# DLRM tower: layer 1 of the previous turn run as one block before the first Gram step, and the row gathers paced by group with a separate semaphore for each group's last gather

A Trainium2 kernel in raw Bass, reviewed for correctness before it was run.

## The reference

~~~python
import numpy as np
import jax
import jax.numpy as jnp
def _softmax(x, axis=-1):
    return jax.nn.softmax(x, axis=axis)
def _gelu(x):
    return jax.nn.gelu(x, approximate=True)
def _silu(x):
    return jax.nn.silu(x)
def _sigmoid(x):
    return jax.nn.sigmoid(x)
def _layernorm(x, axis=-1, eps=1e-05):
    m = jnp.mean(x, axis=axis, keepdims=True)
    v = jnp.var(x, axis=axis, keepdims=True)
    return (x - m) / jnp.sqrt(v + eps)
def _scatter_add(tgt, idx, src, axis=0):
    return tgt.at[idx].add(src)
def _segment_sum(src, seg, n):
    return jax.ops.segment_sum(src, seg, n)
kernel_name = 'mk_dlrm_tower_d1_rec_r8_2a03e6'
def setup_inputs(seed: int=0):
    np.random.seed(seed)
    _w = jnp.asarray
    def _rec_inputs():
        import jax
        import jax.numpy as jnp
        _tk = jax.random.key(seed)
        ids = jnp.stack([jax.random.randint(jax.random.fold_in(_tk, 200 + f), (2048,), 0, v, jnp.int32) for f, v in enumerate([1000, 1000, 125000, 1000, 12500, 1250, 1000, 12500, 1000, 1000, 1250, 1250, 1000, 1000, 1250, 1000, 1250, 1000, 1000, 1250, 1250, 12500, 1250, 1000, 12500, 1000])], axis=1)
        tbl_0 = 0.05 * jax.random.normal(jax.random.fold_in(_tk, 500 + 0), (1000, 128), jnp.float32)
        tbl_1 = 0.05 * jax.random.normal(jax.random.fold_in(_tk, 500 + 1), (1000, 128), jnp.float32)
        tbl_2 = 0.05 * jax.random.normal(jax.random.fold_in(_tk, 500 + 2), (125000, 128), jnp.float32)
        tbl_3 = 0.05 * jax.random.normal(jax.random.fold_in(_tk, 500 + 3), (1000, 128), jnp.float32)
        tbl_4 = 0.05 * jax.random.normal(jax.random.fold_in(_tk, 500 + 4), (12500, 128), jnp.float32)
        tbl_5 = 0.05 * jax.random.normal(jax.random.fold_in(_tk, 500 + 5), (1250, 128), jnp.float32)
        tbl_6 = 0.05 * jax.random.normal(jax.random.fold_in(_tk, 500 + 6), (1000, 128), jnp.float32)
        tbl_7 = 0.05 * jax.random.normal(jax.random.fold_in(_tk, 500 + 7), (12500, 128), jnp.float32)
        tbl_8 = 0.05 * jax.random.normal(jax.random.fold_in(_tk, 500 + 8), (1000, 128), jnp.float32)
        tbl_9 = 0.05 * jax.random.normal(jax.random.fold_in(_tk, 500 + 9), (1000, 128), jnp.float32)
        tbl_10 = 0.05 * jax.random.normal(jax.random.fold_in(_tk, 500 + 10), (1250, 128), jnp.float32)
        tbl_11 = 0.05 * jax.random.normal(jax.random.fold_in(_tk, 500 + 11), (1250, 128), jnp.float32)
        tbl_12 = 0.05 * jax.random.normal(jax.random.fold_in(_tk, 500 + 12), (1000, 128), jnp.float32)
        tbl_13 = 0.05 * jax.random.normal(jax.random.fold_in(_tk, 500 + 13), (1000, 128), jnp.float32)
        tbl_14 = 0.05 * jax.random.normal(jax.random.fold_in(_tk, 500 + 14), (1250, 128), jnp.float32)
        tbl_15 = 0.05 * jax.random.normal(jax.random.fold_in(_tk, 500 + 15), (1000, 128), jnp.float32)
        tbl_16 = 0.05 * jax.random.normal(jax.random.fold_in(_tk, 500 + 16), (1250, 128), jnp.float32)
        tbl_17 = 0.05 * jax.random.normal(jax.random.fold_in(_tk, 500 + 17), (1000, 128), jnp.float32)
        tbl_18 = 0.05 * jax.random.normal(jax.random.fold_in(_tk, 500 + 18), (1000, 128), jnp.float32)
        tbl_19 = 0.05 * jax.random.normal(jax.random.fold_in(_tk, 500 + 19), (1250, 128), jnp.float32)
        tbl_20 = 0.05 * jax.random.normal(jax.random.fold_in(_tk, 500 + 20), (1250, 128), jnp.float32)
        tbl_21 = 0.05 * jax.random.normal(jax.random.fold_in(_tk, 500 + 21), (12500, 128), jnp.float32)
        tbl_22 = 0.05 * jax.random.normal(jax.random.fold_in(_tk, 500 + 22), (1250, 128), jnp.float32)
        tbl_23 = 0.05 * jax.random.normal(jax.random.fold_in(_tk, 500 + 23), (1000, 128), jnp.float32)
        tbl_24 = 0.05 * jax.random.normal(jax.random.fold_in(_tk, 500 + 24), (12500, 128), jnp.float32)
        tbl_25 = 0.05 * jax.random.normal(jax.random.fold_in(_tk, 500 + 25), (1000, 128), jnp.float32)
        _rk = jax.random.fold_in(_tk, 7)
        r_dense_features = 7.22013e-05 + 1.00017 * jax.random.normal(jax.random.fold_in(_rk, 101), (2048, 128), jnp.float32)
        W_top1 = 0.0456912 * jax.random.normal(jax.random.fold_in(_tk, 801), (479, 512), jnp.float32)
        W_top2 = 0.0441942 * jax.random.normal(jax.random.fold_in(_tk, 802), (512, 256), jnp.float32)
        W_top3 = 0.0625 * jax.random.normal(jax.random.fold_in(_tk, 803), (256, 1), jnp.float32)
        b_top1 = jnp.zeros((512,), jnp.float32)
        b_top2 = jnp.zeros((256,), jnp.float32)
        return (r_dense_features, ids, tbl_0, tbl_1, tbl_2, tbl_3, tbl_4, tbl_5, tbl_6, tbl_7, tbl_8, tbl_9, tbl_10, tbl_11, tbl_12, tbl_13, tbl_14, tbl_15, tbl_16, tbl_17, tbl_18, tbl_19, tbl_20, tbl_21, tbl_22, tbl_23, tbl_24, tbl_25, W_top1, b_top1, W_top2, b_top2, W_top3)
    r_dense_features, ids, tbl_0, tbl_1, tbl_2, tbl_3, tbl_4, tbl_5, tbl_6, tbl_7, tbl_8, tbl_9, tbl_10, tbl_11, tbl_12, tbl_13, tbl_14, tbl_15, tbl_16, tbl_17, tbl_18, tbl_19, tbl_20, tbl_21, tbl_22, tbl_23, tbl_24, tbl_25, W_top1, b_top1, W_top2, b_top2, W_top3 = _rec_inputs()
    def _L0_rec_setup():
        import jax, jax.numpy as jnp
        import numpy as np
        FEATURE_NUM = 27
        key = jax.random.key(seed)
        k1, k2 = jax.random.split(key)
        B, N, D = (8192, FEATURE_NUM - 1, 128)
        dense_features = jax.random.normal(k1, (B, D), dtype=jnp.float32)
        sparse_features = jax.random.normal(k2, (B, N, D), dtype=jnp.float32)
        return {'dense_features': dense_features, 'sparse_features': sparse_features}
    _L0_rec_all = _L0_rec_setup()
    _L0_rec_in = {k: v for k, v in _L0_rec_all.items() if k in ()}
    del _L0_rec_all
    return {'r_dense_features': r_dense_features, 'ids': ids, 'tbl_0': tbl_0, 'tbl_1': tbl_1, 'tbl_2': tbl_2, 'tbl_3': tbl_3, 'tbl_4': tbl_4, 'tbl_5': tbl_5, 'tbl_6': tbl_6, 'tbl_7': tbl_7, 'tbl_8': tbl_8, 'tbl_9': tbl_9, 'tbl_10': tbl_10, 'tbl_11': tbl_11, 'tbl_12': tbl_12, 'tbl_13': tbl_13, 'tbl_14': tbl_14, 'tbl_15': tbl_15, 'tbl_16': tbl_16, 'tbl_17': tbl_17, 'tbl_18': tbl_18, 'tbl_19': tbl_19, 'tbl_20': tbl_20, 'tbl_21': tbl_21, 'tbl_22': tbl_22, 'tbl_23': tbl_23, 'tbl_24': tbl_24, 'tbl_25': tbl_25, 'W_top1': W_top1, 'b_top1': b_top1, 'W_top2': W_top2, 'b_top2': b_top2, 'W_top3': W_top3}
def reference(r_dense_features, ids, tbl_0, tbl_1, tbl_2, tbl_3, tbl_4, tbl_5, tbl_6, tbl_7, tbl_8, tbl_9, tbl_10, tbl_11, tbl_12, tbl_13, tbl_14, tbl_15, tbl_16, tbl_17, tbl_18, tbl_19, tbl_20, tbl_21, tbl_22, tbl_23, tbl_24, tbl_25, W_top1, b_top1, W_top2, b_top2, W_top3):
    import jax
    import jax.numpy as jnp
    def _L0_rec_ref(dense_features, sparse_features):
        import jax, jax.numpy as jnp
        import numpy as np
        FEATURE_NUM = 27
        combined = jnp.concatenate([dense_features[:, None, :], sparse_features], axis=1)
        interactions = jnp.einsum('bfd,bgd->bfg', combined, combined)
        iu, ju = jnp.triu_indices(FEATURE_NUM, k=1)
        return interactions[:, iu, ju]
    e = jnp.stack([tbl_0[ids[:, 0]], tbl_1[ids[:, 1]], tbl_2[ids[:, 2]], tbl_3[ids[:, 3]], tbl_4[ids[:, 4]], tbl_5[ids[:, 5]], tbl_6[ids[:, 6]], tbl_7[ids[:, 7]], tbl_8[ids[:, 8]], tbl_9[ids[:, 9]], tbl_10[ids[:, 10]], tbl_11[ids[:, 11]], tbl_12[ids[:, 12]], tbl_13[ids[:, 13]], tbl_14[ids[:, 14]], tbl_15[ids[:, 15]], tbl_16[ids[:, 16]], tbl_17[ids[:, 17]], tbl_18[ids[:, 18]], tbl_19[ids[:, 19]], tbl_20[ids[:, 20]], tbl_21[ids[:, 21]], tbl_22[ids[:, 22]], tbl_23[ids[:, 23]], tbl_24[ids[:, 24]], tbl_25[ids[:, 25]]], axis=1)
    z = _L0_rec_ref(r_dense_features, e)
    z = z.reshape(z.shape[0], -1)
    h = jnp.concatenate([z, r_dense_features], axis=1)
    h = jnp.maximum(h @ W_top1 + b_top1, 0.0)
    h = jnp.maximum(h @ W_top2 + b_top2, 0.0)
    y = h @ W_top3
    return y
_drawn_inputs = setup_inputs
def setup_inputs(seed=0):
    import zlib
    import numpy as np
    out = dict(_drawn_inputs(seed))
    spreads = {'b_top1': (0.0, 0.1), 'b_top2': (0.0, 0.1)}
    factors = {}
    for name, (base, spread) in spreads.items():
        noise = np.random.default_rng([zlib.crc32(name.encode()), seed]).standard_normal(out[name].shape)
        drawn = base * np.exp(spread * noise) if base else spread * noise
        out[name] = jnp.asarray(drawn.astype(out[name].dtype))
    for name, factor in factors.items():
        out[name] = (out[name] * factor).astype(out[name].dtype)
    return out
~~~

## The kernel before

This version passed the check below.

~~~python
import concourse.bass as bass
from concourse import mybir
from contextlib import ExitStack
NUM_HOT = 13
def dlrm_tower(nc, ids, dense, tables, ident, hot_ids, hot_tables, hot_rows, w1, b1, w2, b2, w3, out):
    fp32 = mybir.dt.float32
    fp32r = mybir.dt.float32r
    i16 = mybir.dt.int16
    i32 = mybir.dt.int32
    ALU = mybir.AluOpType
    ACT = mybir.ActivationFunctionType
    P = 128
    TILES = ids.shape[1]
    TURNS = TILES // 2
    NC = len(tables)
    NH = len(hot_tables)
    NR = NC + 1
    NF = NR + NH
    D = dense.shape[2]
    NJ = NF - 1
    HALF_K = 16
    SB = 2 * P
    HP_ROWS, HC = hot_rows.shape
    SLOTS = 3
    AHEAD = 4
    N1, N2 = w1.shape[1], w2.shape[1]
    C1, C2 = N1 // P, N2 // P
    PIECES, FILL = pair_pieces(NF)
    ZC = len(FILL)
    ZP = max(FILL)
    MOVED = 16 * len(PIECES)
    RELUS = C1 + C2
    GROUPS = [list(range(g, min(g + 4, NR))) for g in range(0, NR, 4)]
    NG = len(GROUPS)
    IDS_A = SLOTS
    HOT = [list(range(f, min(f + 2, NH))) for f in range(0, NH, 2)]
    assert NG == 4 and len(HOT) == 7 and C1 == 4 and C2 == 2
    TILE0 = [("hot", 0), ("hot", 1), ("rows", 0, 0), ("hot", 2), ("rows", 0, 1), ("rows", 0, 2), ("hot", 3),
             ("rows", 0, 3), ("hot", 4), ("hot", 5), ("hot", 6)]
    TILE1 = [("rows", 1, g) for g in range(NG)]
    UNITS = TILE0 + TILE1
    U = len(UNITS)
    BANKS = 3
    assert U % BANKS == 0
    STEPS = (TILE0[:7] + [("round_pairs",)] + TILE0[7:] + [("layer", "1a"), ("gram", 0)] + TILE1[:1]
             + [("layer", "1b")] + TILE1[1:3] + [("dense",)] + TILE1[3:] + [("layer", "2"), ("gram", 1), ("layer", "3")])
    ctx = ExitStack()
    with ctx:
        def sb(name, shape, dt=fp32):
            return ctx.enter_context(nc.sbuf_tensor(name, shape, dt))
        def sem(name):
            return ctx.enter_context(nc.semaphore(name))
        base = nc.sbuf_base
        lows = sb("lows", [P, NH * HC * D + (ZC + 1) * N1])
        hot_raw = lows[:, 0:NH * HC * D].rearrange("p (f c d) -> p f c d", f=NH, c=HC)
        w1_raw = lows[:, NH * HC * D:].rearrange("p (c n) -> p c n", n=N1)
        at = (base + 31) // 32 * 32
        hot_lo = nc.alloc_sbuf_tensor_at("hot_lo", [P, NH, HC, D], fp32r, offset=at)
        w1_lo = nc.alloc_sbuf_tensor_at("w1_lo", [P, ZC + 1, N1], fp32r, offset=at + NH * HC * D * 4)
        idx = sb("idx", [P, TILES, NC], i32)
        rows = sb("rows", [P, NR, D])
        feats = sb("feats", [D, 2, P, NF])
        dense_hi = sb("dense_hi", [D, SB], fp32r)
        dense_lo = sb("dense_lo", [D, SB], fp32r)
        gram = sb("gram", [P, NJ * P])
        pairs = sb("pairs", [P, ZC, SB])
        pairs_lo = pairs[:, :, :].bitcast(fp32r)
        pairs_hi = sb("pairs_hi", [P, ZC, SB], fp32r)
        h1 = sb("h1", [P, C1, SB])
        h2 = h1[:, 0:C2, :]
        ident_sb = sb("ident_sb", [P, P])
        w1_hi = sb("w1_hi", [P, ZC + 1, N1], fp32r)
        w2_sb = sb("w2_sb", [P, C1, N2])
        w3_sb = sb("w3_sb", [P, C2])
        b1_sb = sb("b1_sb", [P, C1])
        b2_sb = sb("b2_sb", [P, C2])
        hot_hi = sb("hot_hi", [P, NH, HC, D], fp32r)
        onehot = [sb(f"onehot{n}", [P, HC, SB], fp32r) for n in range(SLOTS)]
        hot_rows_sb = sb("hot_rows_sb", [P, HC])
        ids_b = sb("ids_b", [P, NH, SB], i16)
        y = gram[64:65, 0:TURNS * SB]
        psum = ctx.enter_context(nc.psum_tensor("psum", [P, 8, 512], fp32))
        FP, ROWS_P, GP, HP = (0, 1, 2), 3, (4, 5), (6, 7)
        LAST = (HP[0], FP[0], HP[1], FP[1])
        idx_in = sem("idx_in")
        dense_in = [sem(f"dense_in{t}") for t in range(2)]
        gathered = [[sem(f"gathered{t}_{g}") for g in range(NG)] for t in range(2)]
        raw_in = [sem(f"raw_in{f}") for f in range(NH)]
        ids_in = [sem(f"ids_in{n}") for n in range(2)]
        hot_rows_in = sem("hot_rows_in")
        ident_in = sem("ident_in")
        weights_in = sem("weights_in")
        raw_w1_in = sem("raw_w1_in")
        w1_rounded = sem("w1_rounded")
        w1_split = sem("w1_split")
        zeroed = sem("zeroed")
        pairs_rounded = sem("pairs_rounded")
        pairs_split = sem("pairs_split")
        dense_rounded = sem("dense_rounded")
        dense_split = sem("dense_split")
        hot_rounded = sem("hot_rounded")
        hot_split = sem("hot_split")
        row_numbers = sem("row_numbers")
        compared = sem("compared")
        hot_done = sem("hot_done")
        rows_done = sem("rows_done")
        feats_out = sem("feats_out")
        gram_done = [sem(f"gram_done{h}") for h in range(2)]
        gram_out = [sem(f"gram_out{h}") for h in range(2)]
        pairs_in = [sem(f"pairs_in{t}") for t in range(2)]
        mlp_a = sem("mlp_a")
        mlp_b = sem("mlp_b")
        relu_out = sem("relu_out")
        y_out = sem("y_out")
        stored = sem("stored")
        block = ctx.enter_context(nc.Block())
        def place(*unit):
            n = UNITS.index(unit)
            return n, FP[n % BANKS]
        def wait_feats(eng, s, *unit):
            eng.wait_ge(feats_out, U * s + place(*unit)[0] + 1)
        def wait_rows(eng, s, t, g):
            eng.wait_ge(rows_done, 2 * NG * s + NG * t + g + 1)
        def wait_rows_free(eng, s, t, g):
            if t == 1:
                wait_rows(eng, s, 0, g)
            elif s > 0:
                wait_rows(eng, s - 1, 1, g)
        def copy_gram(eng, copy, h, s, t, first):
            dst = gram[0:NJ, :].rearrange("i (j q h k) -> i j q h k", j=NJ, q=4, h=2)
            if t == 1:
                eng.wait_ge(pairs_in[0], MOVED * (s + 1))
            elif not first:
                eng.wait_ge(pairs_in[1], MOVED * s)
            eng.wait_ge(gram_done[h], 2 * s + t + 1)
            for q in range(4):
                copy(dst[:, :, q, h, :],
                     psum[32 * q:32 * q + NJ, GP[h], 0:HALF_K * NJ].rearrange(
                         "i (k j) -> i j k", j=NJ)).then_inc(gram_out[h], 1)
        def move_pairs(eng, t, pieces):
            for c, p0, n, j0, w in pieces:
                eng.dma_start(pairs[p0:p0 + n * w, c, t * P:(t + 1) * P],
                              gram[0:n, (j0 - 1) * P:(j0 - 1 + w) * P].rearrange(
                                  "i (j b) -> i j b", j=w)).then_inc(pairs_in[t], 16)
        LAST_HERE = PIECES[0::2]
        LAST_ACT = PIECES[1::2]
        @block.sync
        def _(sp):
            def load_ids(s, part):
                a, b = ((0, IDS_A), (IDS_A, NH))[part]
                if s > 0:
                    sp.wait_ge(compared, NH * (s - 1) + b)
                sp.dma_start(ids_b[:, a:b, :].rearrange("p f b -> p (f b)"),
                             hot_ids[s:s + 1, a * SB:b * SB].to_broadcast([P, (b - a) * SB])).then_inc(
                                 ids_in[part], 16)
            def load_dense(s, t):
                wait_rows_free(sp, s, t, 0)
                sp.dma_start(rows[:, 0, :], dense[2 * s + t, :, :]).then_inc(dense_in[t], 16)
            def wait_gram(s, t):
                if s == 0 and t == 0:
                    sp.wait_ge(zeroed, 1)
                elif t == 0:
                    sp.wait_ge(mlp_b, 2 * s - 1)
                for h in range(2):
                    sp.wait_ge(gram_out[h], 4 * (2 * s + t + 1))
            def load_table(f):
                src = hot_tables[f].rearrange("(p c) d -> p c d", c=HC)
                for a, b in ((0, 112), (112, HP_ROWS)):
                    sp.dma_start(hot_raw[a:b, f, :, :], src[a:b, :, :]).then_inc(raw_in[f], 16)
            sp.dma_start(hot_rows_sb[0:HP_ROWS, :], hot_rows).then_inc(hot_rows_in, 16)
            sp.dma_start(idx[:, :, :], ids).then_inc(idx_in, 16)
            sp.dma_start(ident_sb[:, :], ident).then_inc(ident_in, 16)
            load_ids(0, 0)
            load_table(0)
            load_table(1)
            load_table(2)
            load_dense(0, 0)
            load_table(3)
            load_ids(0, 1)
            for f in range(4, NH):
                load_table(f)
            sp.dma_start(w1_raw, w1.rearrange("(c p) n -> p c n", p=P)).then_inc(raw_w1_in, 16)
            sp.dma_start(w2_sb[:, :, :], w2.rearrange("(c p) n -> p c n", p=P)).then_inc(weights_in, 16)
            sp.dma_start(w3_sb[:, :], w3).then_inc(weights_in, 16)
            sp.dma_start(b1_sb[:, :], b1).then_inc(weights_in, 16)
            sp.dma_start(b2_sb[:, :], b2).then_inc(weights_in, 16)
            for s in range(TURNS):
                load_dense(s, 1)
                if s + 1 < TURNS:
                    load_ids(s + 1, 0)
                wait_gram(s, 0)
                move_pairs(sp, 0, PIECES)
                if s + 1 < TURNS:
                    load_ids(s + 1, 1)
                    load_dense(s + 1, 0)
                wait_gram(s, 1)
                move_pairs(sp, 1, PIECES if s + 1 < TURNS else LAST_HERE)
            sp.wait_ge(y_out, TURNS)
            sp.dma_start(out, y).then_inc(stored, 16)
            sp.wait_ge(stored, 16)
        @block.gpsimd
        def _(pool):
            pool.wait_ge(idx_in, 16)
            for s in range(TURNS):
                for t in range(2):
                    if s > 0 and t == 0:
                        pool.wait_ge(gram_done[1], 2 * s)
                    for g, features in enumerate(GROUPS):
                        wait_rows_free(pool, s, t, g)
                        for f in features:
                            if f > 0:
                                pool.indirect_dma_start(
                                    out=rows[:, f, :], out_offset=None, in_=tables[f - 1],
                                    in_offset=bass.IndirectOffsetOnAxis(ap=idx[:, 2 * s + t, f - 1:f], axis=0),
                                ).then_inc(gathered[t][g], 16)
        @block.vector
        def _(dve):
            def copy(o, x):
                return nc.vector.tensor_copy(o, x)
            def rest(f):
                dve.wait_ge(hot_rounded, f + 1)
                nc.vector.tensor_tensor(hot_lo[0:HP_ROWS, f, :, :].rearrange("p c d -> p (c d)"),
                                        hot_raw[0:HP_ROWS, f, :, :].rearrange("p c d -> p (c d)"),
                                        hot_hi[0:HP_ROWS, f, :, :].rearrange("p c d -> p (c d)").bitcast(fp32),
                                        ALU.subtract).then_inc(hot_split, 1)
            def compare(s, f, first):
                if f == 0 or f == IDS_A:
                    dve.wait_ge(ids_in[f // IDS_A], 16 * (s + 1))
                if f >= SLOTS:
                    dve.wait_ge(hot_done, NH * s + f - SLOTS + 1)
                elif not first:
                    dve.wait_ge(hot_done, NH * (s - 1) + (NH - 1 - (NH - 1 - f) % SLOTS) + 1)
                nc.vector.tensor_tensor(
                    onehot[f % SLOTS][0:HP_ROWS, :, :],
                    ids_b[0:HP_ROWS, f:f + 1, :].to_broadcast([HP_ROWS, HC, SB]),
                    psum[0:HP_ROWS, ROWS_P, 0:HC].rearrange("p (c o) -> p c o", o=1).to_broadcast(
                        [HP_ROWS, HC, SB]),
                    ALU.is_equal).then_inc(compared, 1)
            def rest_of_pairs(s):
                dve.wait_ge(pairs_rounded, s + 1)
                nc.vector.tensor_tensor(pairs_lo[0:ZP, :, :].rearrange("p c b -> p (c b)"),
                                        pairs[0:ZP, :, :].rearrange("p c b -> p (c b)"),
                                        pairs_hi[0:ZP, :, :].rearrange("p c b -> p (c b)").bitcast(fp32),
                                        ALU.subtract).then_inc(pairs_split, 1)
            def rest_of_dense(s):
                dve.wait_ge(dense_rounded, s + 1)
                nc.vector.tensor_tensor(dense_lo[:, :],
                                        feats[:, :, :, 0].rearrange("d t n -> d (t n)"),
                                        dense_hi[:, :].bitcast(fp32),
                                        ALU.subtract).then_inc(dense_split, 1)
            def turn(s, first, last):
                for f in range(SLOTS, NH):
                    compare(s, f, first)
                    if first:
                        rest(f)
                if first:
                    dve.wait_ge(w1_rounded, 1)
                    nc.vector.tensor_tensor(w1_lo[:, :, :].rearrange("p c n -> p (c n)"),
                                            w1_raw.rearrange("p c n -> p (c n)"),
                                            w1_hi[:, :, :].rearrange("p c n -> p (c n)").bitcast(fp32),
                                            ALU.subtract).then_inc(w1_split, 1)
                else:
                    rest_of_pairs(s - 1)
                if not last:
                    compare(s + 1, 0, False)
                copy_gram(dve, copy, 1, s, 0, first)
                if not last:
                    compare(s + 1, 1, False)
                    compare(s + 1, 2, False)
                rest_of_dense(s)
                copy_gram(dve, copy, 1, s, 1, first)
            nc.vector.memset(pairs[:, :, :], 0.0).then_inc(zeroed, 1)
            dve.wait_ge(row_numbers, 1)
            for f in range(SLOTS):
                compare(0, f, True)
                rest(f)
            turn(0, True, False)
            with dve.Fori(1, TURNS - 1) as s:
                turn(s, False, False)
            turn(TURNS - 1, False, True)
            rest_of_pairs(TURNS - 1)
        @block.scalar
        def _(act):
            def copy(o, x):
                return nc.scalar.activation(o, x, ACT.Copy)
            def round_hot(f):
                act.wait_ge(raw_in[f], 32)
                copy(hot_hi[0:HP_ROWS, f, :, :].rearrange("p c d -> p (c d)"),
                     hot_raw[0:HP_ROWS, f, :, :].rearrange("p c d -> p (c d)")).then_inc(hot_rounded, 1)
            def round_w1():
                act.wait_ge(raw_w1_in, 16)
                copy(w1_hi[:, :, :].rearrange("p c n -> p (c n)"),
                     w1_raw.rearrange("p c n -> p (c n)")).then_inc(w1_rounded, 1)
            def round_pairs(s):
                for t in range(2):
                    act.wait_ge(pairs_in[t], MOVED * (s + 1))
                copy(pairs_hi[0:ZP, :, :].rearrange("p c b -> p (c b)"),
                     pairs[0:ZP, :, :].rearrange("p c b -> p (c b)")).then_inc(pairs_rounded, 1)
            def copy_hot(s, u):
                n, bank = place("hot", u)
                a, w = HOT[u][0], len(HOT[u])
                act.wait_ge(hot_done, NH * s + a + w)
                copy(feats[:, :, :, NR + a:NR + a + w].rearrange("d t n f -> d (t n) f"),
                     psum[:, bank, 0:w * SB].rearrange("d (f n) -> d n f", f=w)).then_inc(feats_out, 1)
            def copy_rows(s, t, g, first):
                n, bank = place("rows", t, g)
                w = len(GROUPS[g])
                wait_rows(act, s, t, g)
                if g == 0 and not first:
                    act.wait_ge(dense_split, s)
                copy(feats[:, t, :, 4 * g:4 * g + w],
                     psum[:, bank, 0:w * P].rearrange("d (f n) -> d n f", f=w)).then_inc(feats_out, 1)
            def round_dense(s):
                for t in range(2):
                    wait_feats(act, s, "rows", t, 0)
                copy(dense_hi[:, :], feats[:, :, :, 0].rearrange("d t n -> d (t n)")).then_inc(dense_rounded, 1)
            def relu(dst, bias, bank, chunks):
                for n, c in enumerate(chunks):
                    nc.scalar.activation(dst[:, c, :], psum[:, bank, n * SB:(n + 1) * SB], ACT.Relu,
                                         bias=bias[:, c:c + 1]).then_inc(relu_out, 1)
            def last_layer1(s):
                for c in range(C1):
                    act.wait_ge((mlp_a, mlp_b)[c // 2], 2 * s + 1)
                    nc.scalar.activation(h1[:, c, :], psum[:, LAST[c], 0:SB], ACT.Relu,
                                         bias=b1_sb[:, c:c + 1]).then_inc(relu_out, 1)
            def layer1a(s):
                act.wait_ge(mlp_a, 2 * s + 1)
                relu(h1, b1_sb, HP[0], (0, 1))
            def layer1b(s):
                act.wait_ge(mlp_b, 2 * s + 1)
                relu(h1, b1_sb, HP[1], (2, 3))
            def layer2(s):
                act.wait_ge(mlp_a, 2 * s + 2)
                relu(h2, b2_sb, HP[0], (0, 1))
            def layer3(s):
                act.wait_ge(mlp_b, 2 * s + 2)
                copy(y[:, bass.ds(s * SB, SB)], psum[0:1, HP[1], 0:SB]).then_inc(y_out, 1)
            layers = {"1a": layer1a, "1b": layer1b, "2": layer2, "3": layer3}
            def turn(s, first):
                for kind, *n in STEPS:
                    if kind == "hot":
                        copy_hot(s, *n)
                        if first:
                            for f in (2 * n[0] + AHEAD, 2 * n[0] + AHEAD + 1):
                                if f < NH:
                                    round_hot(f)
                            if n[0] == len(HOT) - 1:
                                round_w1()
                    elif kind == "rows":
                        copy_rows(s, *n, first)
                    elif kind == "gram":
                        copy_gram(act, copy, 0, s, *n, first)
                    elif kind == "dense":
                        round_dense(s)
                    elif kind == "round_pairs" and not first:
                        round_pairs(s - 1)
                    elif kind == "layer" and not first:
                        layers[n[0]](s - 1)
            act.wait_ge(hot_rows_in, 16)
            copy(psum[0:HP_ROWS, ROWS_P, 0:HC], hot_rows_sb[0:HP_ROWS, :]).then_inc(row_numbers, 1)
            for f in range(AHEAD):
                round_hot(f)
            turn(0, True)
            act.wait_ge(weights_in, 16 * 4)
            with act.Fori(1, TURNS) as s:
                turn(s, False)
            for h in range(2):
                act.wait_ge(gram_out[h], 8 * TURNS)
            move_pairs(act, 1, LAST_ACT)
            round_pairs(TURNS - 1)
            last_layer1(TURNS - 1)
            layer2(TURNS - 1)
            layer3(TURNS - 1)
        @block.tensor
        def _(pe):
            def wait_bank(s, n):
                if not (isinstance(s, int) and U * s + n < BANKS):
                    pe.wait_ge(feats_out, U * s + n - BANKS + 1)
            def hot(s, u, first):
                n, bank = place("hot", u)
                wait_bank(s, n)
                for f in HOT[u]:
                    pe.wait_ge(compared, NH * s + f + 1)
                    for part in (hot_hi, hot_lo):
                        if first:
                            pe.wait_ge(hot_rounded if part is hot_hi else hot_split, f + 1)
                        for c in range(HC):
                            mm = nc.tensor.matmul(psum[:, bank, (f % 2) * SB:(f % 2 + 1) * SB],
                                                  part[0:HP_ROWS, f, c, :],
                                                  onehot[f % SLOTS][0:HP_ROWS, c, :],
                                                  start=(part is hot_hi and c == 0),
                                                  stop=(part is hot_lo and c == HC - 1))
                    mm.then_inc(hot_done, 1)
            def transposes(s, t, g):
                n, bank = place("rows", t, g)
                if g == 0:
                    pe.wait_ge(dense_in[t], 16 * (s + 1))
                pe.wait_ge(gathered[t][g], 16 * sum(f > 0 for f in GROUPS[g]) * (s + 1))
                wait_bank(s, n)
                for m, f in enumerate(GROUPS[g]):
                    mm = nc.tensor.transpose(psum[:, bank, m * P:(m + 1) * P], rows[:, f, :], ident_sb[:, :])
                mm.then_inc(rows_done, 1)
            def grams(s, t, first):
                wait_feats(pe, s, *(TILE0, TILE1)[t][-1])
                for h in range(2):
                    if not (first and t == 0):
                        pe.wait_ge(gram_out[h], 4 * (2 * s + t))
                    for k in range(HALF_K):
                        for q in range(4):
                            n = 32 * q + HALF_K * h + k
                            mm = nc.tensor.matmul(psum[32 * q:32 * q + NJ, GP[h], k * NJ:(k + 1) * NJ],
                                                  feats[:, t, n, 0:NJ], feats[:, t, n, 1:NF],
                                                  start=True, stop=True)
                    mm.then_inc(gram_done[h], 1)
            def layer1_piece(o, c, n):
                z = (n - 1) % (ZC + 1)
                if n == 0:
                    rows_in, x_hi, x_lo = D, dense_hi[:, :], dense_lo[:, :]
                else:
                    rows_in, x_hi, x_lo = FILL[z], pairs_hi[0:FILL[z], z, :], pairs_lo[0:FILL[z], z, :]
                w_hi, w_lo = (w[0:rows_in, z, c * P:(c + 1) * P] for w in (w1_hi, w1_lo))
                nc.tensor.matmul(o, w_hi, x_hi, start=(n == 0), stop=False)
                nc.tensor.matmul(o, w_hi, x_lo, start=False, stop=False)
                return nc.tensor.matmul(o, w_lo, x_hi, start=False, stop=(n == ZC))
            def layer1(half, done):
                for c in (2 * half, 2 * half + 1):
                    for n in range(ZC + 1):
                        mm = layer1_piece(psum[:, HP[half], (c % 2) * SB:(c % 2 + 1) * SB], c, n)
                mm.then_inc(done, 1)
            def last_layer1(s):
                pe.wait_ge(dense_split, s + 1)
                pe.wait_ge(relu_out, RELUS * s)
                pe.wait_ge(y_out, s)
                pe.wait_ge(feats_out, U * (s + 1))
                for c in range(C1):
                    layer1_piece(psum[:, LAST[c], 0:SB], c, 0)
                pe.wait_ge(pairs_split, s + 1)
                for c in range(C1):
                    for n in range(1, ZC + 1):
                        mm = layer1_piece(psum[:, LAST[c], 0:SB], c, n)
                    if c % 2 == 1:
                        mm.then_inc((mlp_a, mlp_b)[c // 2], 1)
            def layer1a(s):
                pe.wait_ge(pairs_split, s + 1)
                pe.wait_ge(dense_split, s + 1)
                pe.wait_ge(w1_split, 1)
                if not (isinstance(s, int) and s == 0):
                    pe.wait_ge(relu_out, RELUS * s)
                layer1(0, mlp_a)
            def layer1b(s):
                if not (isinstance(s, int) and s == 0):
                    pe.wait_ge(y_out, s)
                layer1(1, mlp_b)
            def layer2(s):
                pe.wait_ge(relu_out, RELUS * s + 2)
                for m in range(C2):
                    for c in range(C1):
                        if m == 0 and c > 1:
                            pe.wait_ge(relu_out, RELUS * s + c + 1)
                        mm = nc.tensor.matmul(psum[:, HP[0], m * SB:(m + 1) * SB],
                                              w2_sb[:, c, m * P:(m + 1) * P], h1[:, c, :],
                                              start=(c == 0), stop=(c == C1 - 1))
                mm.then_inc(mlp_a, 1)
            def layer3(s):
                pe.wait_ge(relu_out, RELUS * (s + 1))
                for m in range(C2):
                    mm = nc.tensor.matmul(psum[0:1, HP[1], 0:SB], w3_sb[:, m:m + 1], h2[:, m, :],
                                          start=(m == 0), stop=(m == C2 - 1))
                mm.then_inc(mlp_b, 1)
            layers = {"1a": layer1a, "1b": layer1b, "2": layer2, "3": layer3}
            def turn(s, first):
                for kind, *n in STEPS:
                    if kind == "hot":
                        hot(s, *n, first)
                    elif kind == "rows":
                        transposes(s, *n)
                    elif kind == "gram":
                        grams(s, *n, first)
                    elif kind == "layer" and not first:
                        layers[n[0]](s - 1)
            pe.wait_ge(ident_in, 16)
            turn(0, True)
            pe.wait_ge(weights_in, 16 * 4)
            with pe.Fori(1, TURNS) as s:
                turn(s, False)
            last_layer1(TURNS - 1)
            layer2(TURNS - 1)
            layer3(TURNS - 1)
def pair_pieces(nf):
    blocks, top = [], nf - 1
    while top > 0:
        w = min(3, top)
        blocks.append((top, top - w + 1, w))
        top -= w
    size = [n * w for n, _, w in blocks]
    def place(fill, at):
        if at == len(blocks):
            return []
        for c in range(len(fill)):
            if fill[c] + size[at] <= 128:
                rest = place(fill[:c] + [fill[c] + size[at]] + fill[c + 1:], at + 1)
                if rest is not None:
                    return [c] + rest
        return None
    chunks = -(-sum(size) // 128)
    while (placed := place([0] * chunks, 0)) is None:
        chunks += 1
    fill, pieces = [0] * chunks, []
    for c, (n, j0, w) in zip(placed, blocks):
        pieces.append((c, fill[c], n, j0, w))
        fill[c] += n * w
    return pieces, fill
def kernel(**inputs):
    import numpy as np
    import concourse.bacc as bacc
    from concourse.bass_utils import run_bass_kernel_spmd
    ids = np.asarray(inputs["ids"])
    dense = np.asarray(inputs["r_dense_features"])
    w1 = np.asarray(inputs["W_top1"])
    tables = [np.asarray(inputs[f"tbl_{f}"]) for f in range(ids.shape[1])]
    batch, d = dense.shape
    nf = len(tables) + 1
    hot = [f for f, x in enumerate(tables) if x.shape[0] == 1000][:NUM_HOT]
    cold = [f for f in range(len(tables)) if f not in hot]
    order = [0] + [f + 1 for f in cold + hot]
    def by_tile(a):
        return a.reshape(batch // 128, 128, -1)
    pieces, fill = pair_pieces(nf)
    rows = np.full((len(fill) + 1, 128), -1)
    row_of = {(i, j): n for n, (i, j) in enumerate(zip(*np.triu_indices(nf, 1)))}
    for c, p0, n, j0, w in pieces:
        for i in range(n):
            for j in range(j0, j0 + w):
                if i < j:
                    rows[c, p0 + w * i + j - j0] = row_of[tuple(sorted((order[i], order[j])))]
    rows[-1, :d] = len(row_of) + np.arange(d)
    padded = np.concatenate([w1, np.zeros((1, w1.shape[1]), w1.dtype)])
    arrays = {
        "ids": by_tile(ids)[:, :, cold].transpose(1, 0, 2),
        "dense": by_tile(dense),
        "ident": np.eye(128, dtype=np.float32),
        "hot_ids": np.ascontiguousarray(ids[:, hot].T).view(np.int16)[:, 0::2].reshape(
            len(hot), batch // 256, 256).transpose(1, 0, 2).reshape(batch // 256, -1),
        "hot_rows": np.arange(1000, dtype=np.float32).reshape(125, 8),
        "w1": padded[rows.ravel()],
        "b1": np.asarray(inputs["b_top1"]).reshape(-1, 128).T,
        "w2": np.asarray(inputs["W_top2"]),
        "b2": np.asarray(inputs["b_top2"]).reshape(-1, 128).T,
        "w3": np.asarray(inputs["W_top3"]).reshape(-1, 128).T,
    }
    for f, x in enumerate(tables):
        arrays[f"table{f}"] = x
    arrays = {k: np.ascontiguousarray(v) for k, v in arrays.items()}
    nc = bacc.Bacc("TRN2", target_bir_lowering=False, num_devices=1, dynamic_dma_scratch_size=8192)
    ap = {k: nc.dram_tensor(k, v.shape, mybir.dt.from_np(v.dtype), kind="ExternalInput").ap()
          for k, v in arrays.items()}
    out = nc.dram_tensor("out", (1, batch), mybir.dt.float32, kind="ExternalOutput").ap()
    dlrm_tower(nc, ap["ids"], ap["dense"], [ap[f"table{f}"] for f in cold], ap["ident"], ap["hot_ids"],
               [ap[f"table{f}"] for f in hot], ap["hot_rows"],
               ap["w1"], ap["b1"], ap["w2"], ap["b2"], ap["w3"], out)
    r = run_bass_kernel_spmd(nc, [arrays], core_ids=[0])
    return r.results[0]["out"].reshape(batch, 1)
~~~

## The change

The change brings the second half of layer 1 forward so that both halves of the previous turn's first layer run back to back, before the Gram products of the current turn's first tile. It also moves the single hold on the gathers at the start of a turn behind the first group and adds finer pacing: the first group of the next turn may start early, and after turn 0 each later group of a tile is issued only once all but the last gather of the group before it have landed. To make "all but the last" an exact count, the last gather of each group gets its own semaphore `gathered_last`. The tensor engine waits on both semaphores before it transposes a group.

~~~diff
--- before.py
+++ after.py
@@ -41,10 +41,10 @@
     UNITS = TILE0 + TILE1
     U = len(UNITS)
     BANKS = 3
     assert U % BANKS == 0
-    STEPS = (TILE0[:7] + [("round_pairs",)] + TILE0[7:] + [("layer", "1a"), ("gram", 0)] + TILE1[:1]
-             + [("layer", "1b")] + TILE1[1:3] + [("dense",)] + TILE1[3:] + [("layer", "2"), ("gram", 1), ("layer", "3")])
+    STEPS = (TILE0[:7] + [("round_pairs",)] + TILE0[7:] + [("layer", "1a"), ("layer", "1b"), ("gram", 0)] + TILE1[:3]
+             + [("dense",)] + TILE1[3:] + [("layer", "2"), ("gram", 1), ("layer", "3")])
     ctx = ExitStack()
     with ctx:
         def sb(name, shape, dt=fp32):
             return ctx.enter_context(nc.sbuf_tensor(name, shape, dt))
@@ -84,8 +84,9 @@
         LAST = (HP[0], FP[0], HP[1], FP[1])
         idx_in = sem("idx_in")
         dense_in = [sem(f"dense_in{t}") for t in range(2)]
         gathered = [[sem(f"gathered{t}_{g}") for g in range(NG)] for t in range(2)]
+        gathered_last = [[sem(f"gathered_last{t}_{g}") for g in range(NG)] for t in range(2)]
         raw_in = [sem(f"raw_in{f}") for f in range(NH)]
         ids_in = [sem(f"ids_in{n}") for n in range(2)]
         hot_rows_in = sem("hot_rows_in")
         ident_in = sem("ident_in")
@@ -125,8 +126,10 @@
             if t == 1:
                 wait_rows(eng, s, 0, g)
             elif s > 0:
                 wait_rows(eng, s - 1, 1, g)
+        def wait_gathered(eng, s, t, g):
+            eng.wait_ge(gathered[t][g], 16 * (sum(f > 0 for f in GROUPS[g]) - 1) * (s + 1))
         def copy_gram(eng, copy, h, s, t, first):
             dst = gram[0:NJ, :].rearrange("i (j q h k) -> i j q h k", j=NJ, q=4, h=2)
             if t == 1:
                 eng.wait_ge(pairs_in[0], MOVED * (s + 1))
@@ -199,21 +202,28 @@
             sp.dma_start(out, y).then_inc(stored, 16)
             sp.wait_ge(stored, 16)
         @block.gpsimd
         def _(pool):
+            def wait_landed(s, t, g):
+                if g > 0:
+                    wait_gathered(pool, s, t, g - 1)
+                elif t == 0:
+                    wait_gathered(pool, s - 1, 1, NG - 1)
             pool.wait_ge(idx_in, 16)
             for s in range(TURNS):
                 for t in range(2):
-                    if s > 0 and t == 0:
-                        pool.wait_ge(gram_done[1], 2 * s)
                     for g, features in enumerate(GROUPS):
                         wait_rows_free(pool, s, t, g)
+                        if s > 0:
+                            wait_landed(s, t, g)
+                        if s > 0 and t == 0 and g == 1:
+                            pool.wait_ge(gram_done[1], 2 * s)
                         for f in features:
                             if f > 0:
                                 pool.indirect_dma_start(
                                     out=rows[:, f, :], out_offset=None, in_=tables[f - 1],
                                     in_offset=bass.IndirectOffsetOnAxis(ap=idx[:, 2 * s + t, f - 1:f], axis=0),
-                                ).then_inc(gathered[t][g], 16)
+                                ).then_inc((gathered_last if f == features[-1] else gathered)[t][g], 16)
         @block.vector
         def _(dve):
             def copy(o, x):
                 return nc.vector.tensor_copy(o, x)
@@ -394,9 +404,10 @@
             def transposes(s, t, g):
                 n, bank = place("rows", t, g)
                 if g == 0:
                     pe.wait_ge(dense_in[t], 16 * (s + 1))
-                pe.wait_ge(gathered[t][g], 16 * sum(f > 0 for f in GROUPS[g]) * (s + 1))
+                wait_gathered(pe, s, t, g)
+                pe.wait_ge(gathered_last[t][g], 16 * (s + 1))
                 wait_bank(s, n)
                 for m, f in enumerate(GROUPS[g]):
                     mm = nc.tensor.transpose(psum[:, bank, m * P:(m + 1) * P], rows[:, f, :], ident_sb[:, :])
                 mm.then_inc(rows_done, 1)
~~~

## The check

The check is the build for the chip, then a run in the instruction-level simulator with its race detector on. The run must end, and the outputs must be finite and agree with the reference within bounds. The ways it can end:

A. it passes
B. a data race: two accesses to the same memory (SBUF, PSUM or DRAM) that nothing orders, a PSUM bank conflict among them
C. a semaphore race: a wait that different increments can meet, or an increment or clear that is not ordered with a wait and can change what the wait sees
D. deadlock or hang: instructions wait on each other for ever, whether the build finds the cycle, the simulator stops, or the run times out
E. NaN or inf turns up in an output or on the way
F. wrong values: finite, but they differ from the reference by more than the check allows
G. a read of memory that was never written or still holds another tile's data, or an access out of bounds
H. the build refuses the kernel: no space, an operand or instruction that the hardware rules do not allow, or a check of the builder such as low-precision accumulation
I. the chip stops the program with an error

## The review, before the run

**Gather counts.** `NR` is 14, so the groups are [0..3], [4..7], [8..11] and [12,13], with 3, 4, 4 and 2 gathers. `features[-1]` is 3, 7, 11 or 13, always positive, so exactly one gather per group goes to `gathered_last`. `gathered[t][g]` therefore grows by 32, 48, 48 and 16 per turn. `wait_gathered` asks for `16 * (sum(f > 0 ...) - 1) * (s + 1)`, the same numbers. Each wait needs every increment issued so far, so no partial mix can meet it. The PE's extra wait, `gathered_last[t][g], 16 * (s + 1)`, is also exact.

**Increments against older waits.** A turn-s gather on `gathered[0][g]` follows `wait_rows(eng, s - 1, 1, g)`. The PE reaches that point only after its own waits for (s-1, 0, g). A gather on `gathered[1][g]` follows rows (s, 0, g), which come after the PE's wait for (s-1, 1, g). Pool's new waits sit in Pool's own order before the next increments of the same semaphore. No later increment can run ahead of an earlier wait.

**Reuse of `rows`.** The old `gram_done[1]` wait before group 0 is gone, so this is the doubtful place. Gathers (s, 0, 0) overwrite `rows[:, 1:4]`, whose only reader is the PE transposes. `wait_rows_free` already waits for transposes (s-1, 1, 0), and those waited for both gather semaphores. Write-after-read and write-after-write are closed without `gram_done`. Grams read `feats`, not `rows`. `idx` is constant after `idx_in`.

**Pool progress.** `wait_landed(s, t, g)` waits for gathers Pool has already issued. At s=1, t=0, g=0 it needs `gathered[1][3] >= 16`, from turn 0. `gram_done[1] >= 2*s` at g == 1 needs only Grams of turn s-1, which precede all turn-s PE work. No cycle appears. For s > 0 the new waits keep fewer gathers in flight in each tile, so the descriptor scratch is under no more pressure.

**Layer 1b moved.**
- Bank `HP[1]`: PE `layer1b(s-1)` waits `y_out >= s-1`, so ACT has read layer 3 of s-2. `layer3(s-1)` waits for all relus.
- Bank `HP[0]`: `layer1a(s-1)` waits `relu_out >= 6(s-1)`. Layer 2 waits +2 before writing, then +3 and +4 for `h1[2]` and `h1[3]`. The relu order 1a, 1b, 2 is unchanged.
- `h1`: ACT overwrites chunks 0 and 1 after its own `mlp_b` wait for layer 3, and chunks 2 and 3 after its `mlp_a` wait for layer 2.
- `dense_hi`/`dense_lo`: the "dense" step still follows ACT's `mlp_b >= 2(s-1)+1` in ACT order. PE has finished reading before the overwrite, and DVE follows `dense_rounded`.
- `pairs`: SP still waits `mlp_b >= 2*s - 1`, which is layer 1b of s-1, because 1b and 3 still alternate.

**Unit order and banks.** `STEPS` still visits `UNITS` in order: TILE0, then `TILE1[:3]`, then `TILE1[3:]`. `rows(1,0)` to `rows(1,2)` need units 8 to 10 copied out. ACT does those before layer 1a, so holding ACT at 1b blocks nothing PE needs first. `grams(s,0)` needs unit 10 and `gram_out >= 8s`, both earlier.

**feats.** ACT's turn-s writes follow `hot_done` or `rows_done`, which PE raises after the turn s-1 Grams. `copy_rows` keeps its `dense_split` wait.

**Build and numerics.** About 63 semaphores are named, against the 256 on the core, of which some are reserved. The loop waits on PE use the multiples 16, 32 and 48 of (s+1), one fewer than before. Shapes, dtypes, start flags and arithmetic are unchanged.

The least trusted place is the Pool stream at the turn boundary, where group 0 now starts before the Grams end. `wait_rows_free` covers it.

A 93%, B 2%, C 2%, D 1.5%, E 0.2%, F 0.5%, G 0.3%, H 0.4%, I 0.1%

Forecast: A

## The result

The version passed the check. It also gave the right result on a Trainium2 chip.

## An earlier try

An earlier version of this change failed with a semaphore race:

~~~text
SemaphoreRace: Pool (I-420) waits for semaphore $110 gathered1_3 >= 16, which can be met by Pool (I-413) (incremented it to 16) and also by Pool (I-416) (incremented it to 32): on hardware the wait may pass after either.
~~~

From that version to this one:

~~~diff
--- before.py
+++ after.py
@@ -85,6 +85,7 @@
         idx_in = sem("idx_in")
         dense_in = [sem(f"dense_in{t}") for t in range(2)]
         gathered = [[sem(f"gathered{t}_{g}") for g in range(NG)] for t in range(2)]
+        gathered_last = [[sem(f"gathered_last{t}_{g}") for g in range(NG)] for t in range(2)]
         raw_in = [sem(f"raw_in{f}") for f in range(NH)]
         ids_in = [sem(f"ids_in{n}") for n in range(2)]
         hot_rows_in = sem("hot_rows_in")
@@ -126,6 +127,8 @@
                 wait_rows(eng, s, 0, g)
             elif s > 0:
                 wait_rows(eng, s - 1, 1, g)
+        def wait_gathered(eng, s, t, g):
+            eng.wait_ge(gathered[t][g], 16 * (sum(f > 0 for f in GROUPS[g]) - 1) * (s + 1))
         def copy_gram(eng, copy, h, s, t, first):
             dst = gram[0:NJ, :].rearrange("i (j q h k) -> i j q h k", j=NJ, q=4, h=2)
             if t == 1:
@@ -202,9 +205,9 @@
         def _(pool):
             def wait_landed(s, t, g):
                 if g > 0:
-                    pool.wait_ge(gathered[t][g - 1], 16 * (sum(f > 0 for f in GROUPS[g - 1]) * (s + 1) - 1))
+                    wait_gathered(pool, s, t, g - 1)
                 elif t == 0:
-                    pool.wait_ge(gathered[1][NG - 1], 16 * (len(GROUPS[NG - 1]) * s - 1))
+                    wait_gathered(pool, s - 1, 1, NG - 1)
             pool.wait_ge(idx_in, 16)
             for s in range(TURNS):
                 for t in range(2):
@@ -219,7 +222,7 @@
                                 pool.indirect_dma_start(
                                     out=rows[:, f, :], out_offset=None, in_=tables[f - 1],
                                     in_offset=bass.IndirectOffsetOnAxis(ap=idx[:, 2 * s + t, f - 1:f], axis=0),
-                                ).then_inc(gathered[t][g], 16)
+                                ).then_inc((gathered_last if f == features[-1] else gathered)[t][g], 16)
         @block.vector
         def _(dve):
             def copy(o, x):
@@ -402,7 +405,8 @@
                 n, bank = place("rows", t, g)
                 if g == 0:
                     pe.wait_ge(dense_in[t], 16 * (s + 1))
-                pe.wait_ge(gathered[t][g], 16 * sum(f > 0 for f in GROUPS[g]) * (s + 1))
+                wait_gathered(pe, s, t, g)
+                pe.wait_ge(gathered_last[t][g], 16 * (s + 1))
                 wait_bank(s, n)
                 for m, f in enumerate(GROUPS[g]):
                     mm = nc.tensor.transpose(psum[:, bank, m * P:(m + 1) * P], rows[:, f, :], ident_sb[:, :])
~~~

## Which parts matter

Each of these was run through the same check:

- the change without its part at lines 206 to 210 (from `if s > 0 and t == 0:`) of the kernel before: passed the check
- the change without its part at lines 215 to 398 (from `).then_inc(gathered[t][g], 16)`) of the kernel before: failed with a semaphore race ("SemaphoreRace: Pool (I-420) waits for semaphore $110 gathered1_3 >= 16, which can be met by Pool (I-413) (incremented it to 16) and also by Pool (I-416) (incremented it to 32): on hardware the wait may pass after either.")

## Why

**The gather counts.** This is the place the runs decide. The thirteen gathers of each tile are indirect DMAs, and within a tile no two gathers of one group are ordered against each other. A wait for them on one shared semaphore is safe only if it asks for the increments of all of them.

`NR` is 14, so the groups hold 3, 4, 4 and 2 gathers with `f > 0`. The change sends the last of each group to its own semaphore: `).then_inc((gathered_last if f == features[-1] else gathered)[t][g], 16)`. `gathered[t][g]` then grows by 32, 48, 48 and 16 per turn. `wait_gathered` asks for `16 * (sum(f > 0 for f in GROUPS[g]) - 1) * (s + 1)`, which is that total.

The earlier try kept one semaphore and waited for `16 * (len(GROUPS[NG - 1]) * s - 1)`. In turn 1 this is 16 out of 32. The tool names both gathers of that group: 16 "can be met by Pool (I-413) (incremented it to 16) and also by Pool (I-416) (incremented it to 32)". The present version without its part at lines 215 to 398 puts all gathers back on `gathered` and fails with the same message. The split of the semaphore is therefore what makes the new Pool waits legal.

On hardware the count is looser still. The Trainium skill, "DMA: Bandwidth & Descriptors", says each software-generated DMA posts its 16 as single increments from 16 engines. Sixteen may thus be a mixture of two unfinished gathers.

**Nothing lost on the reading side.** The transposes need the whole group, so PE now waits on both semaphores: `wait_gathered(pe, s, t, g)` and `pe.wait_ge(gathered_last[t][g], 16 * (s + 1))`. Dropping the second line would leave the read of `rows[:, features[-1], :]` unordered with its gather (not run).

**No later increment overtakes a wait.** Pool's wait on a group precedes Pool's next gathers into that group. PE's waits for a group precede its `rows_done`. `wait_rows_free` holds the next turn's gathers until the matching transposes, or later ones, are done.

**The earlier start of group 0.** The change drops `gram_done[1]` before group 0 and keeps it at `g == 1`. The Grams read `feats`. Only the transposes read `rows`, and `wait_rows(eng, s - 1, 1, g)` orders the overwrite after them. Without the part at lines 206 to 210 the old wait returns and no Pool wait on landing is made. That version also passes, so with the old hold in place the landing waits are not needed; the early start without them was not run.

**Layer 1b moved.**
- PE still waits `pe.wait_ge(y_out, s)` before it writes `HP[1]`, so ACT has read the previous layer 3.
- ACT's "dense" step still follows its `act.wait_ge(mlp_b, 2 * s + 1)`, so `dense_hi` is overwritten after PE has read it. `dense_lo` follows through `dense_rounded`.
- SP's `sp.wait_ge(mlp_b, 2 * s - 1)` still means layer 1b of the turn before, because layers 1b and 3 still alternate on `mlp_b`.
- Moving "dense" ahead of layer 1b in `STEPS` would stop ACT: `round_dense` waits for the copy of `("rows", 1, 0)`, which ACT itself makes later (not run).

**Not settled.** The layer move was never run with the gather change removed, nor removed on its own. Its safety rests on the passing run and on the reading above. No timing is shown, so whether the pacing helps is unknown.

## On a chip

This version also gave the right result on a Trainium2 chip, so little is open for it; one right run does not by itself show that a wait is free of races, since a bad mixture of increments depends on timing. This rests on the skill page "DMA: Bandwidth & Descriptors", which reports stale reads when two DMAs in flight shared one semaphore.

## The review in hindsight

The forecast was right. The deciding step was "Each wait needs every increment issued so far, so no partial mix can meet it", reached after counting 3, 4, 4 and 2 gathers and the totals 32, 48, 48 and 16. The earlier try and the run without lines 215 to 398 both fail exactly where that sentence stops being true.

The review then put its least trust in the Pool stream at the turn boundary, for the reuse of `rows`. The failing wait in the earlier try is at that boundary too, the first landing wait of turn 1, but its trouble was the count and not the buffer. The answer given for the buffer, `wait_rows_free`, agrees with the passing run. No real flaw stands out in the steps it took.

## What to carry to other kernels

When a change lets an engine wait for "all but the last" of several DMAs in flight, check that the threshold equals the sum of every increment issued on that semaphore. A smaller threshold on a shared semaphore can be met by different DMAs; giving the DMA that is not waited for its own semaphore lets the count of the others be exact. Then check that every consumer of the whole group is ordered after all of its DMAs, as PE is here by waiting on both semaphores.
